# Splitting the adjacency tile loads and their buffer releases from two-slice tiles into single slices

A Trainium2 kernel in raw Bass, reviewed for correctness before it was run.

## The reference

~~~python
import numpy as np
import jax
import jax.numpy as jnp
def _softmax(x, axis=-1):
    return jax.nn.softmax(x, axis=axis)
def _gelu(x):
    return jax.nn.gelu(x, approximate=True)
def _silu(x):
    return jax.nn.silu(x)
def _sigmoid(x):
    return jax.nn.sigmoid(x)
def _layernorm(x, axis=-1, eps=1e-05):
    m = jnp.mean(x, axis=axis, keepdims=True)
    v = jnp.var(x, axis=axis, keepdims=True)
    return (x - m) / jnp.sqrt(v + eps)
def _scatter_add(tgt, idx, src, axis=0):
    return tgt.at[idx].add(src)
def _segment_sum(src, seg, n):
    return jax.ops.segment_sum(src, seg, n)
kernel_name = 'mk_adj_resnorm_d2_adj_r2_38c70a'
def setup_inputs(seed: int=0):
    np.random.seed(seed)
    _w = jnp.asarray
    def _rec_inputs():
        import jax
        import jax.numpy as jnp
        _gk = jax.random.key(seed)
        x = -0.0005207 + 1.001 * jax.random.normal(jax.random.fold_in(_gk, 1), (8192, 128), jnp.float32)
        _a = jax.random.bernoulli(jax.random.fold_in(_gk, 2), 0.00195312, (8192, 8192))
        _a = jnp.logical_or(_a, jnp.eye(8192, dtype=bool))
        _af = _a.astype(jnp.float32)
        _af = _af * jax.random.uniform(jax.random.fold_in(_gk, 3), (8192, 8192), jnp.float32, 0.05, 1)
        adj = _af
        return (x, adj)
    x, adj = _rec_inputs()
    def _L0_gnn_setup():
        import jax, jax.numpy as jnp
        import numpy as np
        N = 8192
        C = 128
        F = 128
        key = jax.random.key(seed)
        k1, k2, k3, k4 = jax.random.split(key, 4)
        X = jax.random.normal(k1, (N, C), dtype=jnp.float32)
        adj = jax.random.uniform(k2, (N, N), dtype=jnp.float32)
        W = jax.random.normal(k3, (C, F), dtype=jnp.float32) * 0.05
        b = jax.random.normal(k4, (F,), dtype=jnp.float32) * 0.05
        return {'X': X, 'adj': adj, 'W': W, 'b': b}
    _L0_gnn_all = _L0_gnn_setup()
    _L0_gnn_in = {k: v for k, v in _L0_gnn_all.items() if k in ('W', 'b')}
    del _L0_gnn_all
    def _L1_gnn_setup():
        import jax, jax.numpy as jnp
        import numpy as np
        EPS = 1e-06
        PN_SCALE = 1.0
        def pair_norm(x):
            x = x - jnp.mean(x, axis=0, keepdims=True)
            rownorm_mean = jnp.sqrt(jnp.mean(jnp.sum(x * x, axis=1) + EPS))
            return PN_SCALE * x / rownorm_mean
        key = jax.random.key(seed)
        k1, k2, k3, k4 = jax.random.split(key, 4)
        N, IN, OUT = (8192, 128, 128)
        x = jax.random.normal(k1, (N, IN), dtype=jnp.float32)
        adj = jax.random.uniform(k2, (N, N), dtype=jnp.float32)
        bound = float(np.sqrt(6.0 / (IN + OUT)))
        weight = jax.random.uniform(k3, (IN, OUT), dtype=jnp.float32, minval=-bound, maxval=bound)
        self_weight = jax.random.uniform(k4, (IN, OUT), dtype=jnp.float32, minval=-bound, maxval=bound)
        return {'x': x, 'adj': adj, 'weight': weight, 'self_weight': self_weight}
    _L1_gnn_all = _L1_gnn_setup()
    _L1_gnn_in = {k: v for k, v in _L1_gnn_all.items() if k in ('weight', 'self_weight')}
    del _L1_gnn_all
    return {'x': x, 'adj': adj, 'L0_gnn_W': _L0_gnn_in['W'], 'L0_gnn_b': _L0_gnn_in['b'], 'L1_gnn_weight': _L1_gnn_in['weight'], 'L1_gnn_self_weight': _L1_gnn_in['self_weight']}
def reference(x, adj, L0_gnn_W, L0_gnn_b, L1_gnn_weight, L1_gnn_self_weight):
    import jax
    import jax.numpy as jnp
    def _L0_gnn_ref(X, adj, W, b):
        import jax, jax.numpy as jnp
        import numpy as np
        N = 8192
        C = 128
        F = 128
        adj_hat = adj + jnp.eye(adj.shape[0], dtype=adj.dtype)
        d_inv_sqrt = 1.0 / jnp.sqrt(jnp.sum(adj_hat, axis=1))
        adj_norm = adj_hat * d_inv_sqrt[:, None] * d_inv_sqrt[None, :]
        out = adj_norm @ (X @ W) + b
        return jax.nn.relu(out)
    def _L1_gnn_ref(x, adj, weight, self_weight):
        import jax, jax.numpy as jnp
        import numpy as np
        EPS = 1e-06
        PN_SCALE = 1.0
        def pair_norm(x):
            x = x - jnp.mean(x, axis=0, keepdims=True)
            rownorm_mean = jnp.sqrt(jnp.mean(jnp.sum(x * x, axis=1) + EPS))
            return PN_SCALE * x / rownorm_mean
        support = x @ weight
        output = support + adj @ support
        output = output + x @ self_weight
        output = jax.nn.relu(output)
        return pair_norm(output)
    x = _layernorm(x + _L0_gnn_ref(x, adj, L0_gnn_W, L0_gnn_b), axis=-1)
    x = _layernorm(x + _L1_gnn_ref(x, adj, L1_gnn_weight, L1_gnn_self_weight), axis=-1)
    return x
_drawn_inputs = setup_inputs
def setup_inputs(seed=0):
    import zlib
    import numpy as np
    out = dict(_drawn_inputs(seed))
    spreads = {}
    factors = {}
    for name, (base, spread) in spreads.items():
        noise = np.random.default_rng([zlib.crc32(name.encode()), seed]).standard_normal(out[name].shape)
        drawn = base * np.exp(spread * noise) if base else spread * noise
        out[name] = jnp.asarray(drawn.astype(out[name].dtype))
    for name, factor in factors.items():
        out[name] = (out[name] * factor).astype(out[name].dtype)
    return out
~~~

## The kernel before

This version passed the check below.

Parts that the change does not touch are left out, as marked.

~~~python
import concourse.bass as bass
from concourse import mybir
from collections import defaultdict, deque
from contextlib import ExitStack
from dataclasses import dataclass, field
@dataclass
class Chunk:
    kind: str
    row: int
    col: int
    q: int
    layers: tuple = ()
    cached: bool = False
    act: bool = False
    summed: bool = False
    stage: int = -1
    tail: int = -1
    buf: str = ""
    load: int = -1
    after: tuple = ()
    freed: tuple = ()
    base: int = -1
    stats: tuple = ()
    visit: int = -1
@dataclass
class Visit:
    row: int
    layers: tuple
    phase: int
    cols: list
# ... lines 31 to 39 left out
def graph_kernel(nc, x, xT, adjT, adjN, W0, b_rows, W1, Wself, out):
    f32 = mybir.dt.float32
    f32r = mybir.dt.float32r
    ACT = mybir.ActivationFunctionType
    ALU = mybir.AluOpType
    AX = mybir.AxisListType
    P = 128
    N = x.shape[0]
    F = x.shape[1]
    assert F == P
    BLK = 1024
    NB = N // BLK
    assert NB == 8
    Q = 4
    JB = 2
    TILE = JB * BLK
    HALF = 512
    H = 2
    G = HALF // P
    BG = BLK // P
    DEEP = 4
    EPS_LN = 1e-5
    EPS_PN = 1e-6
    L0, L1 = 0, 1
    EXTRA = {6: [(4, 5)], 7: [(5, 6), (3, 4)]}
    chunks = []
    visits = []
    def multiply_block(into, row, col, layers, visit, **more):
        for q in range(Q):
            into.append(Chunk("mul", row, col, q, layers=layers, visit=visit, **more))
    def new_visit(row, layers, phase, cols, **more):
        visits.append(Visit(row, layers, phase, cols, **more))
        return len(visits) - 1
    TAIL = 2 * Q
    products = []
    beside = defaultdict(list)
    for k in range(NB):
        sums = []
        for c in range(k + 1, NB):
            for q in range(Q):
                sums.append(Chunk("sum", k, c, q, act=(q % 2 == 0 if k == 0 else q != 3), stage=k))
        kept = [Chunk("keep", k, k, q, stage=k) for q in range(Q)]
        if k == 0:
            chunks += kept + sums
            continue
        first = len(products)
        multiply_block(products, k - 1, k - 1, (L0,), new_visit(k - 1, (L0,), 1, [k - 1], first=(k == 1)),
                       cached=True, stage=k)
        for i in range(k, NB):
            multiply_block(products, i, k - 1, (L0,), new_visit(i, (L0,), 1, [k - 1], first=(k == 1)),
                           summed=True, stage=k)
        for i, c in EXTRA.get(k, ()):
            multiply_block(products, i, c, (L0,), new_visit(i, (L0,), 1, [c]), stage=k)
        for n in range(first, len(products)):
            products[n].tail = n - (len(products) - TAIL)
# ... lines 95 to 101 left out
    for n in range(-Q, len(products)):
        if n >= 0:
            chunks.append(products[n])
        chunks += beside[n]
    def add_visit(row, layers, phase, cols, cached=False, **more):
        v = new_visit(row, layers, phase, cols, **more)
        for c in cols:
            multiply_block(chunks, row, c, layers, v, cached=cached)
    add_visit(NB - 1, (L0,), 2, [NB - 1], cached=True, final=True)
    add_visit(2, (L0,), 2, [3])
# ... lines 112 to 119 left out
    add_visit(7, (L1,), 3, [7, 6, 5, 4, 3, 2, 1, 0], last=True)
    for k in (0, 1):
        add_visit(k, (L1,), 3, list(range(k, -1, -1)), last=True)
    for k in (2, 3, 4, 5):
        add_visit(k, (L1,), 3, list(range(k + 1, -1, -1)), last=True)
    add_visit(6, (L1,), 3, [7, 6, 5, 4, 3, 2, 1, 0], last=True)
    DUAL_ROWS = [v.row for v in visits if v.layers == (L0, L1) and v.final]
    FINAL_ROWS = [v.row for v in visits if v.final]
    LAST_ROWS = [v.row for v in visits if v.last]
    assert sorted(FINAL_ROWS) == sorted(LAST_ROWS) == list(range(NB))
    ORDER = {row: m for m, row in enumerate(FINAL_ROWS)}
    done = [(c.layers[l], c.row, c.col, c.q) for c in chunks if c.kind == "mul" for l in range(len(c.layers))]
    assert len(done) == len(set(done)) == 2 * NB * NB * Q
    after_row0 = next(c for c in chunks if c.stage == 1)
    slices = stats = act_sums = dve_sums = 0
    for chunk in chunks:
        if chunk.kind == "mul":
            chunk.base = slices
            slices += JB
            chunk.stats = tuple(range(stats, stats + len(chunk.layers)))
            stats += len(chunk.layers)
            chunk.freed = ("split", slices)
            visits[chunk.visit].end = slices
        elif chunk.kind == "sum" and chunk.act:
            act_sums += 1
            chunk.freed = ("act", act_sums)
        elif chunk.kind == "sum":
            dve_sums += 1
            chunk.freed = ("dve", dve_sums)
    BORROWED = {"s34": NB - 1, "s56": NB - 1, "z67": 5, "z45": 3, "z23": 1}
    LATE = ("z67", "z45", "z23")
    free_buffers = deque([(f"raw{r}", ()) for r in range(4)] + [(b, ()) for b in BORROWED])
    loads = defaultdict(int)
    phase1_last = {}
    late = False
    for chunk in chunks:
        if chunk.kind == "keep" or chunk.cached:
            continue
        phase = visits[chunk.visit].phase if chunk.kind == "mul" else 1
        if phase == 3 and not late:
            late = True
            free_buffers.extend((b, ("split", chunk.base)) for b in LATE)
        while phase < 3 and free_buffers[0][0] in BORROWED and (
                phase == 2 or chunk.stage > BORROWED[free_buffers[0][0]]):
            free_buffers.popleft()
        chunk.buf, chunk.after = free_buffers.popleft()
        loads[chunk.buf] += 1
        chunk.load = loads[chunk.buf]
        free_buffers.append((chunk.buf, chunk.freed))
        if phase == 1:
            phase1_last[chunk.buf] = chunk.freed
    stat_end = [0] * stats
    for chunk in chunks:
        for s in chunk.stats:
            stat_end[s] = chunk.base + JB
    kept_end = {(c.row, c.q): c.base + JB for c in chunks if c.cached}
    act_sums_of = [sum(1 for c in chunks if c.kind == "sum" and c.act and c.stage <= k) for k in range(NB)]
    free = {0: None, 1: None}
    l0_out = l1_out = dual_out = added_out = turn = 0
    rows_done = 0
    for v in visits:
        v.done = rows_done
        if v.layers == (L0, L1):
            v.sets = {L0: 0, L1: 1}
            turn = 0
        else:
            v.sets = {v.layers[0]: turn}
            turn = 1 - turn
        for l, s in v.sets.items():
            v.waits[l] = free[s]
        if L0 in v.layers:
            if v.final:
                free[v.sets[L0]] = ("row", (rows_done + 1) * 2)
            else:
                l0_out += 1
                free[v.sets[L0]] = ("l0", l0_out)
            if L1 in v.layers:
                dual_out += not v.added
# ... lines 198 to 204 left out
        if v.final:
            rows_done += 1
    mul_chunks = [c for c in chunks if c.kind == "mul"]
    last_chunk = {}
    for n, c in enumerate(mul_chunks):
        last_chunk[c.visit] = n
    def ended(n, ago):
        at = n - ago - 1
        if at < 0:
            return None
        v = mul_chunks[at].visit
        return v if last_chunk[v] == at else None
    place = {id(c): n for n, c in enumerate(mul_chunks)}
    def since_row(n):
        for at in range(n - 1, -1, -1):
            v = mul_chunks[at].visit
            if last_chunk[v] == at and visits[v].final:
                return visits[v].row, n - 1 - at
        return None, -1
    def since_last(n):
        for at in range(n - 1, -1, -1):
            v = mul_chunks[at].visit
            if last_chunk[v] == at and visits[v].last:
                return visits[v], n - 1 - at
        return None, -1
    ctx = ExitStack()
    with ctx:
        def sb(name, shape, dt=f32):
            return ctx.enter_context(nc.sbuf_tensor(name, shape, dt))
        def pb(name):
            return ctx.enter_context(nc.psum_tensor(name, [P, HALF], f32))
        def sem(name):
            return ctx.enter_context(nc.semaphore(name))
        zr = sb("zr", [P, NB * BLK])
        s1 = sb("s1", [P, NB * BLK])
        ux = sb("ux", [P, NB * BLK])
        o1 = sb("o1", [P, NB * BLK])
        raw_own = [sb(f"raw{r}", [P, TILE]) for r in range(4)]
        hi = [sb(f"hi{r}", [P, BLK], f32r) for r in range(DEEP)]
        lo = [sb(f"lo{r}", [P, BLK], f32r) for r in range(DEEP)]
        rhi = [sb(f"rhi{r}", [P, JB * P], f32r) for r in range(DEEP)]
        rlo = [sb(f"rlo{r}", [P, JB * P], f32r) for r in range(DEEP)]
        t1 = sb("t1", [P, HALF])
        t2 = sb("t2", [P, HALF])
# ... lines 249 to 263 left out
        mv = sb("mv", [P, 2])
        xT_blk = s1[:, 0:BLK]
        colsum = s1[:, BLK:2 * BLK]
        rsum = [s1[:, 2 * BLK + r * NB * BG:2 * BLK + (r + 1) * NB * BG] for r in range(2)]
        kept = o1
        raw = {f"raw{r}": raw_own[r][:, :] for r in range(4)}
        raw |= {"s34": s1[:, 3 * BLK:5 * BLK], "s56": s1[:, 5 * BLK:7 * BLK],
                "z67": zr[:, 6 * BLK:8 * BLK], "z45": zr[:, 4 * BLK:6 * BLK], "z23": zr[:, 2 * BLK:4 * BLK]}
        ones = w1
        ost = w0[:, 0:H * NB * 6]
# ... lines 274 to 276 left out
        MEAN, RSTD, TMP, BIAS = (f * (N // P) for f in (6, 7, 8, 9))
        BATCH = NB // 2
        NACT = BATCH + 1
# ... lines 280 to 284 left out
        sums = [pC, pD]
        loaded = {b: sem(f"loaded_{b}") for b in raw}
        kept_in = [sem(f"kept_in{q}") for q in range(Q)]
        consts_in = sem("consts_in")
# ... lines 289 to 294 left out
        slice_multiplied = sem("slice_multiplied")
        act_summed = sem("act_summed")
        dve_summed = sem("dve_summed")
        col_step = sem("col_step")
# ... lines 299 to 327 left out
        fin_sum = sem("fin_sum")
        fin_stats = sem("fin_stats")
        root_step = sem("root_step")
        fin_root = sem("fin_root")
        fin_var = sem("fin_var")
        pn_ready = sem("pn_ready")
        o_normed = sem("o_normed")
        o_turned = sem("o_turned")
        o_added = sem("o_added")
        sum_stats = sem("sum_stats")
        ln_ready = sem("ln_ready")
        act_normed = sem("act_normed")
        dve_normed = sem("dve_normed")
        out_done = sem("out_done")
        raw_free = {"split": slice_split, "act": act_summed, "dve": dve_summed}
        bank_free = {"row": row_summed, "l0": l0_read, "dual": dual_read, "added": dual_added, "l1": l1_read}
        block = ctx.enter_context(nc.Block())
        def half(t, k, h):
            return t[:, k * BLK + h * HALF:k * BLK + (h + 1) * HALF]
        def groups(ap):
            return ap.rearrange("p (g f) -> p g f", f=P)
        def landed(chunk):
            if chunk.kind == "keep" or chunk.cached:
                return kept_in[chunk.q], 16 * (chunk.row + 1)
            return loaded[chunk.buf], 16 * chunk.load
        def slice_of(chunk, j):
            if chunk.kind == "keep" or chunk.cached:
                return kept[:, chunk.q * TILE + j * BLK:chunk.q * TILE + (j + 1) * BLK]
            return raw[chunk.buf][:, j * BLK:(j + 1) * BLK]
        @block.sync
        def _(sp):
            for chunk in chunks:
                if chunk.kind == "keep":
                    if chunk.row > 0:
                        sp.wait_ge(slice_split, kept_end[chunk.row - 1, chunk.q])
                    sp.dma_start(kept[:, chunk.q * TILE:(chunk.q + 1) * TILE],
                                 adjT[chunk.row, chunk.col, chunk.q]).then_inc(kept_in[chunk.q], 16)
                elif chunk.buf:
                    if chunk.after:
                        by, count = chunk.after
                        sp.wait_ge(raw_free[by], count)
                    src = adjN if chunk.kind == "sum" else adjT
                    sp.dma_start(raw[chunk.buf], src[chunk.row, chunk.col, chunk.q]).then_inc(loaded[chunk.buf], 16)
        @block.gpsimd
        def _(pool):
            pool.dma_start(w0[:, :], W0).then_inc(consts_in, 16)
            pool.dma_start(w1[:, :], W1).then_inc(consts_in, 16)
            pool.dma_start(t1[:, 0:P], Wself).then_inc(consts_in, 16)
            pool.dma_start(rows[:, :], b_rows).then_inc(consts_in, 16)
            pool.dma_start(xT_blk, xT[:, 0:BLK]).then_inc(xT_in, 16)
            pool.memset(ident[:, :], 0.0).then_inc(ident_zero, 1)
            pool.wait_ge(ident_zero, 1)
            pool.affine_select(out=ident[:, :], in_=ident[:, :], compare_op=ALU.not_equal, fill=1.0,
                               base=0, pattern=[[-1, P]], channel_multiplier=1).then_inc(ident_ready, 1)
            for k in range(1, NB):
                pool.wait_ge(y_done, k * H)
                pool.dma_start(xT_blk, xT[:, k * BLK:(k + 1) * BLK]).then_inc(xT_in, 16)
            pool.wait_ge(y_done, NB * H)
            pool.wait_ge(sums_closed, NB)
            for b in ("s34", "s56"):
                by, count = phase1_last[b]
                pool.wait_ge(raw_free[by], count)
            for k in FINAL_ROWS:
                pool.dma_start(groups(s1[:, k * BLK:(k + 1) * BLK]),
                               x[k * BLK:(k + 1) * BLK, :].rearrange("(g p) f -> p g f", p=P)).then_inc(x_in[k], 16)
            def store(k):
                pool.dma_start(out[k * BLK:(k + 1) * BLK, :].rearrange("(g p) f -> p g f", p=P),
                               groups(zr[:, k * BLK:(k + 1) * BLK])).then_inc(out_done, 16)
            def store_act(k):
                pool.wait_ge(act_normed, k + 1)
                store(k)
            def store_dve(i):
                pool.wait_ge(dve_normed, i + 1)
                store(i + NACT)
            for k in range(NACT - 1):
                store_act(k)
            for i in range(NB - NACT - 1):
                store_dve(i)
            store_act(NACT - 1)
            store_dve(NB - NACT - 1)
            pool.wait_ge(out_done, 16 * NB)
        @block.scalar
        def _(act):
            S = nc.scalar
            def split_hi(chunk):
                for l, s in zip(chunk.layers, chunk.stats):
                    src = (zr, s1)[l]
                    if l == L0:
                        act.wait_ge(z_ready, chunk.col + 1)
                    else:
                        act.wait_ge(s1_ready, ORDER[chunk.col] * H + chunk.q // 2 + 1)
                    if s >= DEEP:
                        act.wait_ge(slice_multiplied, stat_end[s - DEEP])
                    at = chunk.col * BLK + chunk.q * JB * P
                    S.activation(rhi[s % DEEP][:, :], src[:, at:at + JB * P], ACT.Copy)
                act.wait_ge(*landed(chunk))
                for j in range(JB):
                    n = chunk.base + j
                    if n >= DEEP:
                        act.wait_ge(slice_multiplied, n - DEEP + 1)
                    S.activation(hi[n % DEEP][:, :], slice_of(chunk, j), ACT.Copy).then_inc(hi_ready, 1)
            def sum_rows(chunk):
                act.wait_ge(*landed(chunk))
                for j in range(JB):
                    g = chunk.col * BG + chunk.q * JB + j
                    ins = S.activation(slice_of(chunk, j), slice_of(chunk, j), ACT.Copy,
                                       accum_out=rsum[chunk.row % 2][:, g:g + 1])
                ins.then_inc(act_summed, 1)
            def read_sums(k):
                act.wait_ge(sums_closed, k + 1)
                if k > 0:
                    act.wait_ge(deg_turned, k)
                for h in range(H):
                    ins = S.activation((t1, t2)[h][:, :], sums[h][:, :], ACT.Copy)
                ins.then_inc(sums_read, 1)
            def degree_root(k):
                act.wait_ge(deg_ready, k + 1)
                S.activation(sq[:, :], deg[:, :], ACT.Sqrt).then_inc(deg_root, 1)
            def copy_dual(v):
                act.wait_ge(slice_multiplied, v.end)
                for h in range(H):
                    ins = S.activation(half(o1, v.row, h), acc[v.sets[L1]][h][:, :], ACT.Copy)
                ins.then_inc(dual_read, 1)
            def root_var(k, h):
                g = ORDER[k] * H + h
                act.wait_ge(var_ready, g + 1)
                S.activation(sq[:, 0:G], nw[:, 0:G], ACT.Sqrt).then_inc(var_root, 1)
            def copy_x1T(k, h):
                g = ORDER[k] * H + h
# ... lines 457 to 460 left out
            def norm_x1(k, h):
                g = ORDER[k] * H + h
                act.wait_ge(norm_ready, g + 1)
                for j in range(G):
                    ins = S.activation(half(ux, k, h)[:, j * P:j * P + P], (pA, pB)[h][:, j * P:j * P + P], ACT.Identity,
                                       bias=nbias[:, h * G + j:h * G + j + 1], scale=rstd[:, h * G + j:h * G + j + 1])
                ins.then_inc(x1_ready, 1)
            def copy_s1(k, h):
                act.wait_ge(s1_made, ORDER[k] * H + h + 1)
# ... lines 470 to 474 left out
            def after_rows(n):
                row, at = since_row(n)
                if row is None:
                    return
                if at == 3:
                    root_var(row, 0)
# ... lines 481 to 488 left out
                if at == 7:
                    copy_x1T(row, 1)
                    copy_s1(row, 1)
            for chunk in chunks:
                if chunk is after_row0:
                    degree_root(0)
                if chunk.kind == "sum":
                    if chunk.act:
                        sum_rows(chunk)
                    if chunk.stage == 0 and chunk.col == 1 and chunk.q == 2:
                        read_sums(0)
                if chunk.kind != "mul":
                    continue
                n = place[id(chunk)]
                split_hi(chunk)
                v = ended(n, 0)
                if v is not None and visits[v].layers == (L0, L1) and not visits[v].added:
                    copy_dual(visits[v])
                after_rows(n)
                if chunk.stage > 0 and chunk.tail == 2:
                    read_sums(chunk.stage)
                if chunk.stage > 0 and chunk.tail == 5:
                    degree_root(chunk.stage)
                v, at = since_last(n)
                if at == 1:
# ... lines 514 to 524 left out
            def norm_groups(k, js):
                for j in js:
                    zg = zr[:, k * BLK + j * P:k * BLK + (j + 1) * P]
                    ins = S.activation(zg, zg, ACT.Identity, bias=s1[:, BIAS + k * BG + j:BIAS + k * BG + j + 1],
                                       scale=s1[:, RSTD + k * BG + j:RSTD + k * BG + j + 1])
                return ins
            def last_norm(k):
                norm_groups(k, range(BG)).then_inc(act_normed, 1)
# ... lines 533 to 553 left out
        def _(dve):
            V = nc.vector
            class Chain:
                def __init__(self, s, base):
                    self.s, self.base, self.count = s, base, 0
                def __call__(self, ins):
                    self.count += 1
                    ins.then_inc(self.s, 1)
                    dve.wait_ge(self.s, self.base + self.count)
            V.memset(pick[:, :].bitcast(f32), 0.0).then_inc(pick_zero, 1)
            dve.wait_ge(pick_zero, 1)
            V.memset(pick[:, NB - 1:NB].bitcast(f32), 1.0).then_inc(setup, 1)
            dve.wait_ge(consts_in, 64)
            V.tensor_add(wsum[:, :], w1[:, :], t1[:, 0:P]).then_inc(setup, 1)
            def split_lo(chunk):
                for j in range(JB):
                    n = chunk.base + j
                    dve.wait_ge(hi_ready, n + 1)
                    if j == 0:
                        at = chunk.col * BLK + chunk.q * JB * P
                        for l, s in zip(chunk.layers, chunk.stats):
                            V.tensor_sub(rlo[s % DEEP][:, :], (zr, s1)[l][:, at:at + JB * P],
                                         rhi[s % DEEP][:, :].bitcast(f32))
                    V.tensor_sub(lo[n % DEEP][:, :], slice_of(chunk, j),
                                 hi[n % DEEP][:, :].bitcast(f32)).then_inc(slice_split, 1)
            def sum_rows(chunk):
                dve.wait_ge(*landed(chunk))
                g = chunk.col * BG + chunk.q * JB
                V.tensor_reduce(rsum[chunk.row % 2][:, g:g + JB],
                                raw[chunk.buf].rearrange("p (g j) -> p g j", g=JB),
                                AX.X, ALU.add).then_inc(dve_summed, 1)
            def sum_kept(chunk):
                k, q = chunk.row, chunk.q
                dve.wait_ge(*landed(chunk))
                if q == 0:
                    if k > 0:
                        dve.wait_ge(sums_closed, k)
                    V.tensor_add(colsum, slice_of(chunk, 0), slice_of(chunk, 1)).then_inc(col_step, 1)
                    return
                for j in range(JB):
                    dve.wait_ge(col_step, k * (JB * Q - 1) + q * JB + j - 1)
                    V.tensor_add(colsum, colsum, slice_of(chunk, j)).then_inc(col_step, 1)
            def newton(step, r, v, tmp):
                step(V.tensor_mul(tmp, r, r))
                step(V.tensor_mul(tmp, tmp, v))
                step(V.tensor_scalar(tmp, tmp, -0.5, 1.5, ALU.mult, ALU.add))
            DEG_STEPS = 6
            def degree(k):
                if k < NB - 1:
                    dve.wait_ge(act_summed, act_sums_of[k])
                    dve.wait_ge(dve_summed, sum(1 for c in chunks if c.kind == "sum" and not c.act and c.stage <= k))
                    V.tensor_reduce(own[:, :], rsum[k % 2][:, (k + 1) * BG:].rearrange("p (c g) -> p g c", g=BG),
                                    AX.X, ALU.add).then_inc(deg_step, 1)
                else:
                    V.memset(own[:, :], 0.0).then_inc(deg_step, 1)
                dve.wait_ge(deg_step, k * DEG_STEPS + 1)
                dve.wait_ge(deg_turned, k + 1)
                V.scalar_tensor_tensor(deg[:, :], own[:, :], 1.0, pA[:, 0:BG], ALU.add, ALU.add).then_inc(deg_ready, 1)
            def make_z(k):
                step = Chain(deg_step, k * DEG_STEPS + 1)
                dve.wait_ge(deg_root, k + 1)
                dk = d[:, k * BG:(k + 1) * BG]
                for b, rows in (("z23", (2, 3)), ("z45", (4, 5)), ("z67", (6, 7))):
                    if k in rows:
                        by, count = phase1_last[b]
                        dve.wait_ge(raw_free[by], count)
                step(V.reciprocal(dk, sq[:, :]))
                newton(step, dk, deg[:, :], nw[:, :])
                step(V.tensor_mul(dk, dk, nw[:, :]))
                for h in range(H):
                    dve.wait_ge(y_done, k * H + (h + 1))
                    last = V.tensor_mul(groups(half(zr, k, h)), groups((pA, pB)[h][:, :]),
                                        d[:, k * BG + h * G:k * BG + (h + 1) * G].unsqueeze(2).to_broadcast([P, G, P]))
                last.then_inc(z_ready, 1)
                assert step.count + 1 == DEG_STEPS
            def add_visit_up(v):
                dve.wait_ge(slice_multiplied, v.end)
                for h in range(H):
                    u, a = half(ux, v.row, h), acc[v.sets[L0]][h][:, :]
                    ins = V.tensor_copy(u, a) if v.first else V.tensor_add(u, u, a)
                ins.then_inc(l0_read, 1)
            def moments(step, six, mean, var, tmp):
                V.tensor_add(mean, six[:, :, 1], six[:, :, 4])
                V.tensor_sub(tmp, six[:, :, 1], six[:, :, 4])
                step(V.tensor_add(var, six[:, :, 2], six[:, :, 5]))
                V.tensor_scalar_mul(mean, mean, 0.5)
                V.scalar_tensor_tensor(tmp, tmp, 0.25, tmp, ALU.mult, ALU.mult)
                step(V.tensor_scalar(var, var, 1.0 / P, EPS_LN, ALU.mult, ALU.add))
                return V.tensor_add(var, var, tmp)
            SUM_STEPS, STATS_STEPS, ROOT_STEPS = 4, 3, 5
            UPD_STEPS = SUM_STEPS + STATS_STEPS + ROOT_STEPS
            def sum_row(v):
# ... lines 646 to 652 left out
                for h in range(H):
                    ins = V.tensor_add((t1, t2)[h][:, :], half(ux, v.row, h), acc[v.sets[L0]][h][:, :])
                    ins.then_inc(row_summed, 1)
            def update_sum(k, h):
                g = ORDER[k] * H + h
# ... lines 658 to 665 left out
                step(V.scalar_tensor_tensor(p, p, 0.0, half(s1, k, h), ALU.max, ALU.add))
                assert step.count == SUM_STEPS, step.count
            def update_stats(k, h):
                g = ORDER[k] * H + h
# ... lines 670 to 674 left out
                moments(step, st[:, :, :], mean[:, :], nw[:, 0:G], deg[:, G:2 * G]).then_inc(var_ready, 1)
                assert step.count == STATS_STEPS, step.count
            def update_norm(k, h):
                g = ORDER[k] * H + h
# ... lines 679 to 686 left out
                V.scalar_tensor_tensor(nbias[:, h * G:(h + 1) * G], mean[:, :], -1.0, r,
                                       ALU.mult, ALU.mult).then_inc(norm_ready, 1)
                assert step.count == ROOT_STEPS, step.count
            def add_self(k, h):
                g = ORDER[k] * H + h
                dve.wait_ge(s1_made, g + 1)
                if k in DUAL_ROWS:
                    v = next(v for v in visits if v.row == k and v.layers == (L0, L1) and v.final)
                    dve.wait_ge(dual_added if v.added else dual_read, v.out)
                    ins = V.tensor_add(half(o1, k, h), half(o1, k, h), pD[:, :])
                else:
                    ins = V.tensor_copy(half(o1, k, h), pD[:, :])
                ins.then_inc(self_added, 1)
            def add_l1(v):
                dve.wait_ge(slice_multiplied, v.end)
# ... lines 702 to 705 left out
            def add_dual(v):
                dve.wait_ge(slice_multiplied, v.end)
                dve.wait_ge(dual_read, max(w.out for w in visits if w.layers == (L0, L1) and w.row == v.row and not w.final))
                for h in range(H):
                    last = V.tensor_add(half(o1, v.row, h), half(o1, v.row, h), acc[v.sets[L1]][h][:, :])
# ... lines 711 to 717 left out
            def after_rows(n):
                row, at = since_row(n)
                if row is None:
                    return
                if at == 0:
                    v = visits[mul_chunks[n - 1].visit]
# ... lines 724 to 737 left out
                if at == 7:
                    add_self(row, 1)
            for chunk in chunks:
                if chunk is after_row0:
                    degree(0)
                    make_z(0)
                if chunk.kind == "sum":
                    if not chunk.act:
                        sum_rows(chunk)
                    continue
                if chunk.kind == "keep":
                    sum_kept(chunk)
                    continue
                n = place[id(chunk)]
                split_lo(chunk)
                v = ended(n, 1)
                if v is not None and L0 in visits[v].layers and not visits[v].final:
                    add_visit_up(visits[v])
                if v is not None and visits[v].layers == (L1,) and not visits[v].last:
                    add_l1(visits[v])
                after_rows(n)
                if chunk.stage > 0 and chunk.tail == 4:
                    degree(chunk.stage)
                if chunk.stage > 0 and chunk.tail == 6:
                    make_z(chunk.stage)
                v, at = since_last(n)
                if at == 0:
# ... lines 765 to 781 left out
            def add_x1(k):
# ... lines 783 to 785 left out
                for h in range(H):
                    dve.wait_ge(o_added, k * H + (h + 1))
                    for j in range(h * G, (h + 1) * G):
                        at = k * (BG * 6) + j * 6
                        last = V.bn_stats(s1[:, at:at + 6], zr[:, k * BLK + j * P:k * BLK + (j + 1) * P])
                last.then_inc(sum_stats, 1)
            root = Chain(root_step, 0)
            for b in range(2):
# ... lines 794 to 797 left out
                def spot(first):
                    return s1[:, first + at:first + at + size]
                var = d[:, at:at + size]
                moments(root, s1[:, 6 * at:6 * (at + size)].rearrange("p (g t) -> p g t", t=6), spot(MEAN), var,
# ... lines 802 to 811 left out
            for k in range(NACT, NB):
                for j in range(BG):
                    zg = zr[:, k * BLK + j * P:k * BLK + (j + 1) * P]
                    last = V.tensor_scalar(zg, zg, s1[:, RSTD + k * BG + j:RSTD + k * BG + j + 1],
                                           s1[:, BIAS + k * BG + j:BIAS + k * BG + j + 1], ALU.mult, ALU.add)
                last.then_inc(dve_normed, 1)
        @block.tensor
        def _(pe):
            T = nc.tensor
            closed = [0]
            def add_sums(chunk, n):
                pe.wait_ge(sums_read, closed[0])
                to = pick[:, NB - 1 - chunk.row:NB - 1 - chunk.row + P]
                for h in range(H):
                    for mov in (hi, lo):
                        last = T.matmul(sums[h][:, :], to, mov[n % DEEP][:, h * HALF:(h + 1) * HALF],
                                        start=False, stop=False, skip_group_check=True)
                return last
            def multiply(chunk):
                v = visits[chunk.visit]
                opens = chunk.base == v.end - len(v.cols) * Q * JB
                for j in range(JB):
                    n = chunk.base + j
                    pe.wait_ge(slice_split, n + 1)
                    end = n == v.end - 1
                    for l, s in zip(chunk.layers, chunk.stats):
                        banks = acc[v.sets[l]]
                        if opens and j == 0 and v.waits[l]:
                            pe.wait_ge(bank_free[v.waits[l][0]], v.waits[l][1])
                        a, b = rhi[s % DEEP][:, j * P:(j + 1) * P], rlo[s % DEEP][:, j * P:(j + 1) * P]
                        for h in range(H):
                            part = slice(h * HALF, (h + 1) * HALF)
                            T.matmul(banks[h][:, :], a, hi[n % DEEP][:, part], start=(opens and j == 0), stop=False,
                                     skip_group_check=True)
                            T.matmul(banks[h][:, :], a, lo[n % DEEP][:, part], start=False, stop=False,
                                     skip_group_check=True)
                        for h in range(H):
                            part = slice(h * HALF, (h + 1) * HALF)
                            last = T.matmul(banks[h][:, :], b, hi[n % DEEP][:, part], start=False, stop=end,
                                            skip_group_check=True)
                    if chunk.summed:
                        last = add_sums(chunk, n)
                    last.then_inc(slice_multiplied, 1)
            def close_sums(k):
                pe.wait_ge(col_step, (k + 1) * (JB * Q - 1))
                to = pick[:, NB - 1 - k:NB - 1 - k + P].bitcast(f32)
                for h in range(H):
# ... lines 859 to 870 left out
            def first_product(k):
                pe.wait_ge(deg_ready, k + 1)
                pe.wait_ge(xT_in, k * 16 + 16)
                for h in range(H):
# ... lines 875 to 878 left out
                    last.then_inc(y_done, 1)
            def turn(src, dst):
                for j in range(G):
                    last = T.transpose(dst[:, j * P:j * P + P], src[:, j * P:j * P + P], ident[:, :])
# ... lines 883 to 939 left out
def kernel(x, adj, L0_gnn_W, L0_gnn_b, L1_gnn_weight, L1_gnn_self_weight):
# ... lines 941 to 963 left out
    args = [nc.dram_tensor(f"in_{name}", a.shape, f32, kind="ExternalInput").ap() for name, a in arrays.items()]
    out = nc.dram_tensor("out", (n, f), f32, kind="ExternalOutput").ap()
# ... lines 966 to 969 left out
~~~

## The change

Each adjacency tile of 2048 columns used to be loaded by one DMA, and its buffer was handed back only when both 1024-column slices had been consumed. The new version issues one DMA per slice, so ScalarE can start on the first slice before the second arrives. The DMA queue can also refill the first half of a buffer as soon as that half has been split or summed. The release counts, the landed counts and the row-sum counts are rewritten per slice to match.

~~~diff
--- before.py
+++ after.py
@@ -137,16 +137,16 @@
             chunk.base = slices
             slices += JB
             chunk.stats = tuple(range(stats, stats + len(chunk.layers)))
             stats += len(chunk.layers)
-            chunk.freed = ("split", slices)
+            chunk.freed = tuple(("split", chunk.base + j + 1) for j in range(JB))
             visits[chunk.visit].end = slices
         elif chunk.kind == "sum" and chunk.act:
-            act_sums += 1
-            chunk.freed = ("act", act_sums)
+            act_sums += JB
+            chunk.freed = tuple(("act", act_sums - JB + j + 1) for j in range(JB))
         elif chunk.kind == "sum":
             dve_sums += 1
-            chunk.freed = ("dve", dve_sums)
+            chunk.freed = (("dve", dve_sums),) * JB
     BORROWED = {"s34": NB - 1, "s56": NB - 1, "z67": 5, "z45": 3, "z23": 1}
     LATE = ("z67", "z45", "z23")
     free_buffers = deque([(f"raw{r}", ()) for r in range(4)] + [(b, ()) for b in BORROWED])
     loads = defaultdict(int)
@@ -157,9 +157,9 @@
             continue
         phase = visits[chunk.visit].phase if chunk.kind == "mul" else 1
         if phase == 3 and not late:
             late = True
-            free_buffers.extend((b, ("split", chunk.base)) for b in LATE)
+            free_buffers.extend((b, (("split", chunk.base),) * JB) for b in LATE)
         while phase < 3 and free_buffers[0][0] in BORROWED and (
                 phase == 2 or chunk.stage > BORROWED[free_buffers[0][0]]):
             free_buffers.popleft()
         chunk.buf, chunk.after = free_buffers.popleft()
@@ -172,9 +172,9 @@
     for chunk in chunks:
         for s in chunk.stats:
             stat_end[s] = chunk.base + JB
     kept_end = {(c.row, c.q): c.base + JB for c in chunks if c.cached}
-    act_sums_of = [sum(1 for c in chunks if c.kind == "sum" and c.act and c.stage <= k) for k in range(NB)]
+    act_sums_of = [sum(JB for c in chunks if c.kind == "sum" and c.act and c.stage <= k) for k in range(NB)]
     free = {0: None, 1: None}
     l0_out = l1_out = dual_out = added_out = turn = 0
     rows_done = 0
     for v in visits:
@@ -345,12 +345,12 @@
         def half(t, k, h):
             return t[:, k * BLK + h * HALF:k * BLK + (h + 1) * HALF]
         def groups(ap):
             return ap.rearrange("p (g f) -> p g f", f=P)
-        def landed(chunk):
+        def landed(chunk, j):
             if chunk.kind == "keep" or chunk.cached:
                 return kept_in[chunk.q], 16 * (chunk.row + 1)
-            return loaded[chunk.buf], 16 * chunk.load
+            return loaded[chunk.buf], 16 * (JB * (chunk.load - 1) + j + 1)
         def slice_of(chunk, j):
             if chunk.kind == "keep" or chunk.cached:
                 return kept[:, chunk.q * TILE + j * BLK:chunk.q * TILE + (j + 1) * BLK]
             return raw[chunk.buf][:, j * BLK:(j + 1) * BLK]
@@ -362,13 +362,16 @@
                         sp.wait_ge(slice_split, kept_end[chunk.row - 1, chunk.q])
                     sp.dma_start(kept[:, chunk.q * TILE:(chunk.q + 1) * TILE],
                                  adjT[chunk.row, chunk.col, chunk.q]).then_inc(kept_in[chunk.q], 16)
                 elif chunk.buf:
-                    if chunk.after:
-                        by, count = chunk.after
-                        sp.wait_ge(raw_free[by], count)
                     src = adjN if chunk.kind == "sum" else adjT
-                    sp.dma_start(raw[chunk.buf], src[chunk.row, chunk.col, chunk.q]).then_inc(loaded[chunk.buf], 16)
+                    for j in range(JB):
+                        if chunk.after:
+                            by, count = chunk.after[j]
+                            sp.wait_ge(raw_free[by], count)
+                        part = slice(j * BLK, (j + 1) * BLK)
+                        sp.dma_start(raw[chunk.buf][:, part],
+                                     src[chunk.row, chunk.col, chunk.q][:, part]).then_inc(loaded[chunk.buf], 16)
         @block.gpsimd
         def _(pool):
             pool.dma_start(w0[:, :], W0).then_inc(consts_in, 16)
             pool.dma_start(w1[:, :], W1).then_inc(consts_in, 16)
@@ -384,9 +387,9 @@
                 pool.dma_start(xT_blk, xT[:, k * BLK:(k + 1) * BLK]).then_inc(xT_in, 16)
             pool.wait_ge(y_done, NB * H)
             pool.wait_ge(sums_closed, NB)
             for b in ("s34", "s56"):
-                by, count = phase1_last[b]
+                by, count = phase1_last[b][-1]
                 pool.wait_ge(raw_free[by], count)
             for k in FINAL_ROWS:
                 pool.dma_start(groups(s1[:, k * BLK:(k + 1) * BLK]),
                                x[k * BLK:(k + 1) * BLK, :].rearrange("(g p) f -> p g f", p=P)).then_inc(x_in[k], 16)
@@ -419,21 +422,21 @@
                     if s >= DEEP:
                         act.wait_ge(slice_multiplied, stat_end[s - DEEP])
                     at = chunk.col * BLK + chunk.q * JB * P
                     S.activation(rhi[s % DEEP][:, :], src[:, at:at + JB * P], ACT.Copy)
-                act.wait_ge(*landed(chunk))
                 for j in range(JB):
+                    act.wait_ge(*landed(chunk, j))
                     n = chunk.base + j
                     if n >= DEEP:
                         act.wait_ge(slice_multiplied, n - DEEP + 1)
                     S.activation(hi[n % DEEP][:, :], slice_of(chunk, j), ACT.Copy).then_inc(hi_ready, 1)
             def sum_rows(chunk):
-                act.wait_ge(*landed(chunk))
                 for j in range(JB):
+                    act.wait_ge(*landed(chunk, j))
                     g = chunk.col * BG + chunk.q * JB + j
                     ins = S.activation(slice_of(chunk, j), slice_of(chunk, j), ACT.Copy,
                                        accum_out=rsum[chunk.row % 2][:, g:g + 1])
-                ins.then_inc(act_summed, 1)
+                    ins.then_inc(act_summed, 1)
             def read_sums(k):
                 act.wait_ge(sums_closed, k + 1)
                 if k > 0:
                     act.wait_ge(deg_turned, k)
@@ -576,16 +579,16 @@
                                          rhi[s % DEEP][:, :].bitcast(f32))
                     V.tensor_sub(lo[n % DEEP][:, :], slice_of(chunk, j),
                                  hi[n % DEEP][:, :].bitcast(f32)).then_inc(slice_split, 1)
             def sum_rows(chunk):
-                dve.wait_ge(*landed(chunk))
+                dve.wait_ge(*landed(chunk, JB - 1))
                 g = chunk.col * BG + chunk.q * JB
                 V.tensor_reduce(rsum[chunk.row % 2][:, g:g + JB],
                                 raw[chunk.buf].rearrange("p (g j) -> p g j", g=JB),
                                 AX.X, ALU.add).then_inc(dve_summed, 1)
             def sum_kept(chunk):
                 k, q = chunk.row, chunk.q
-                dve.wait_ge(*landed(chunk))
+                dve.wait_ge(*landed(chunk, JB - 1))
                 if q == 0:
                     if k > 0:
                         dve.wait_ge(sums_closed, k)
                     V.tensor_add(colsum, slice_of(chunk, 0), slice_of(chunk, 1)).then_inc(col_step, 1)
@@ -614,9 +617,9 @@
                 dve.wait_ge(deg_root, k + 1)
                 dk = d[:, k * BG:(k + 1) * BG]
                 for b, rows in (("z23", (2, 3)), ("z45", (4, 5)), ("z67", (6, 7))):
                     if k in rows:
-                        by, count = phase1_last[b]
+                        by, count = phase1_last[b][-1]
                         dve.wait_ge(raw_free[by], count)
                 step(V.reciprocal(dk, sq[:, :]))
                 newton(step, dk, deg[:, :], nw[:, :])
                 step(V.tensor_mul(dk, dk, nw[:, :]))
~~~

## The check

The check is the build for the chip, then a run in the instruction-level simulator with its race detector on. The run must end, and the outputs must be finite and agree with the reference within bounds. The ways it can end:

A. it passes
B. a data race: two accesses to the same memory (SBUF, PSUM or DRAM) that nothing orders, a PSUM bank conflict among them
C. a semaphore race: a wait that different increments can meet, or an increment or clear that is not ordered with a wait and can change what the wait sees
D. deadlock or hang: instructions wait on each other for ever, whether the build finds the cycle, the simulator stops, or the run times out
E. NaN or inf turns up in an output or on the way
F. wrong values: finite, but they differ from the reference by more than the check allows
G. a read of memory that was never written or still holds another tile's data, or an access out of bounds
H. the build refuses the kernel: no space, an operand or instruction that the hardware rules do not allow, or a check of the builder such as low-precision accumulation
I. the chip stops the program with an error

## The review, before the run

**Load semaphores (least trust).** `loaded[b]` is one semaphore per buffer. Before the change it had one DMA in flight at a time. The next load waited on `raw_free`, and the consumer that raised `raw_free` had waited for the previous load, itself or through the ScalarE copy that it follows. Now SP issues two DMAs into the same buffer, both with `.then_inc(loaded[chunk.buf], 16)`. The consumer of the first slice waits for `16 * (JB * (chunk.load - 1) + j + 1)`.

The first use is sum chunk (row 0, col 1, q 0) in `raw0`, with `load = 1` and `after = ()`. SP issues half 0 and half 1 back to back with no wait between them. ScalarE's `sum_rows` then waits for `loaded_raw0 >= 16`.

Two unordered DMAs can each add 16, so half 1 alone can meet that wait, or a mix of partial increments from both. The Trainium skill's DMA page says completion is not FIFO per issuing engine. It also says a shared semaphore can pass its threshold before the earlier DMA has fully landed, and asks for one semaphore per in-flight slot. Issue order on the sync queue therefore does not close this.

The second-slice wait is weak too. Once half 0 is released by `("split", base + 1)` or the first `act_summed` increment, SP may issue half 0 of load L+1. Half 1 of load L may still be in flight, because nothing that released half 0 waited for it. With the semaphore at 32(L-1)+16, the new half 0 can raise it to 32L. That meets `landed(chunk, 1)` of load L.

The rest of the kernel avoids this pattern. `kept_in` has one semaphore per q and is reloaded only after `slice_split`. `x_in[k]` is one per row. `xT_in` is serialized by `y_done`. `consts_in` and `out_done` are waited on only at their full totals. Only `loaded` now has intermediate thresholds with several DMAs outstanding.

**Release counts.** For a mul chunk, half j is free at `slice_split >= base + j + 1`. The DVE subtraction that raises it reads both the raw slice and `hi`, so ScalarE's read is also done. Safe.

For ScalarE sums, `act_sums += JB` matches the `then_inc` now inside the loop. The counts for the two halves are `act_sums - 1` and `act_sums`. `act_sums_of` sums JB per chunk, so `degree` still waits for all of them. Safe.

VectorE sums still increment once per chunk, and `freed` repeats the same count for both halves. `degree` counts 1 per chunk. Safe.

**DVE readers of raw.** `sum_rows` waits on `landed(chunk, JB - 1)`, the total of both halves. For a VectorE sum chunk, neither half is refilled until `dve_summed`, so that threshold needs both DMAs. `split_lo` relies on `hi_ready`, so it inherits ScalarE's weak wait.

**Borrowed regions.** `phase1_last[b][-1]` takes the later half's count, so both pool's x loads into `s1` and `make_z` writing `zr` still wait for the whole buffer. The `LATE` entries repeat the same count for both halves.

**Kept tiles.** `landed` ignores j for them, and the full-tile DMA is unchanged.

**Deadlock.** SP waits for weaker or equal conditions than before, in the same order, so no new cycle appears.

**Shapes and numerics.** `src[row, col, q][:, part]` and `raw[buf][:, part]` are both [128, 1024] fp32. Arithmetic is unchanged. PSUM banks and the `start` flags are untouched.

If the simulator completed same-queue DMAs in order and its detector accepted that, the values would be right. A detector that treats DMA completions as unordered should object at ScalarE's first `landed(chunk, 0)` wait, either as a semaphore race or as the read of raw it fails to order.

Chances: A 10%, B 7%, C 78%, D 1%, E 0.5%, F 1%, G 1.5%, H 0.5%, I 0.5%.

Forecast: C.

## The result

The version failed with a semaphore race.

~~~text
SemaphoreRace: Activation (I-2152) waits for semaphore $100 loaded_raw0 >= 16, which can be met by SP (I-56) (incremented it to 16) and also by SP (I-57) (incremented it to 32): on hardware the wait may pass after either.
~~~

## The repair

A later version passed the same check. Against the failing version:

~~~diff
--- before.py
+++ after.py
@@ -277,19 +277,19 @@
         MEAN, RSTD, TMP, BIAS = (f * (N // P) for f in (6, 7, 8, 9))
         BATCH = NB // 2
         NACT = BATCH + 1
         acc = [[pb(f"acc{s}{h}") for h in range(H)] for s in range(2)]
         pA = pb("pA")
         pB = pb("pB")
         pC = pb("pC")
         pD = pb("pD")
         sums = [pC, pD]
-        loaded = {b: sem(f"loaded_{b}") for b in raw}
+        loaded = {(b, j): sem(f"loaded_{b}_{j}") for b in raw for j in range(JB)}
         kept_in = [sem(f"kept_in{q}") for q in range(Q)]
         consts_in = sem("consts_in")
         ident_zero = sem("ident_zero")
         ident_ready = sem("ident_ready")
         pick_zero = sem("pick_zero")
         setup = sem("setup")
         hi_ready = sem("hi_ready")
         slice_split = sem("slice_split")
         slice_multiplied = sem("slice_multiplied")
@@ -343,19 +343,19 @@
         bank_free = {"row": row_summed, "l0": l0_read, "dual": dual_read, "added": dual_added, "l1": l1_read}
         block = ctx.enter_context(nc.Block())
         def half(t, k, h):
             return t[:, k * BLK + h * HALF:k * BLK + (h + 1) * HALF]
         def groups(ap):
             return ap.rearrange("p (g f) -> p g f", f=P)
         def landed(chunk, j):
             if chunk.kind == "keep" or chunk.cached:
                 return kept_in[chunk.q], 16 * (chunk.row + 1)
-            return loaded[chunk.buf], 16 * (JB * (chunk.load - 1) + j + 1)
+            return loaded[chunk.buf, j], 16 * chunk.load
         def slice_of(chunk, j):
             if chunk.kind == "keep" or chunk.cached:
                 return kept[:, chunk.q * TILE + j * BLK:chunk.q * TILE + (j + 1) * BLK]
             return raw[chunk.buf][:, j * BLK:(j + 1) * BLK]
         @block.sync
         def _(sp):
             for chunk in chunks:
                 if chunk.kind == "keep":
                     if chunk.row > 0:
@@ -364,19 +364,19 @@
                                  adjT[chunk.row, chunk.col, chunk.q]).then_inc(kept_in[chunk.q], 16)
                 elif chunk.buf:
                     src = adjN if chunk.kind == "sum" else adjT
                     for j in range(JB):
                         if chunk.after:
                             by, count = chunk.after[j]
                             sp.wait_ge(raw_free[by], count)
                         part = slice(j * BLK, (j + 1) * BLK)
                         sp.dma_start(raw[chunk.buf][:, part],
-                                     src[chunk.row, chunk.col, chunk.q][:, part]).then_inc(loaded[chunk.buf], 16)
+                                     src[chunk.row, chunk.col, chunk.q][:, part]).then_inc(loaded[chunk.buf, j], 16)
         @block.gpsimd
         def _(pool):
             pool.dma_start(w0[:, :], W0).then_inc(consts_in, 16)
             pool.dma_start(w1[:, :], W1).then_inc(consts_in, 16)
             pool.dma_start(t1[:, 0:P], Wself).then_inc(consts_in, 16)
             pool.dma_start(rows[:, :], b_rows).then_inc(consts_in, 16)
             pool.dma_start(xT_blk, xT[:, 0:BLK]).then_inc(xT_in, 16)
             pool.memset(ident[:, :], 0.0).then_inc(ident_zero, 1)
             pool.wait_ge(ident_zero, 1)
@@ -574,26 +574,27 @@
                     dve.wait_ge(hi_ready, n + 1)
                     if j == 0:
                         at = chunk.col * BLK + chunk.q * JB * P
                         for l, s in zip(chunk.layers, chunk.stats):
                             V.tensor_sub(rlo[s % DEEP][:, :], (zr, s1)[l][:, at:at + JB * P],
                                          rhi[s % DEEP][:, :].bitcast(f32))
                     V.tensor_sub(lo[n % DEEP][:, :], slice_of(chunk, j),
                                  hi[n % DEEP][:, :].bitcast(f32)).then_inc(slice_split, 1)
             def sum_rows(chunk):
-                dve.wait_ge(*landed(chunk, JB - 1))
+                for j in range(JB):
+                    dve.wait_ge(*landed(chunk, j))
                 g = chunk.col * BG + chunk.q * JB
                 V.tensor_reduce(rsum[chunk.row % 2][:, g:g + JB],
                                 raw[chunk.buf].rearrange("p (g j) -> p g j", g=JB),
                                 AX.X, ALU.add).then_inc(dve_summed, 1)
             def sum_kept(chunk):
                 k, q = chunk.row, chunk.q
-                dve.wait_ge(*landed(chunk, JB - 1))
+                dve.wait_ge(*landed(chunk, 0))
                 if q == 0:
                     if k > 0:
                         dve.wait_ge(sums_closed, k)
                     V.tensor_add(colsum, slice_of(chunk, 0), slice_of(chunk, 1)).then_inc(col_step, 1)
                     return
                 for j in range(JB):
                     dve.wait_ge(col_step, k * (JB * Q - 1) + q * JB + j - 1)
                     V.tensor_add(colsum, colsum, slice_of(chunk, j)).then_inc(col_step, 1)
             def newton(step, r, v, tmp):
~~~

## Which parts matter

Each of these was run through the same check:

- only the part of the repair at lines 583 to 583 (from `dve.wait_ge(*landed(chunk, JB - 1))`) of the failing version: failed with a semaphore race, as before
- only the part of the repair at lines 590 to 590 (from `dve.wait_ge(*landed(chunk, JB - 1))`) of the failing version: failed with a semaphore race, as before
- the repair without its part at lines 583 to 583 (from `dve.wait_ge(*landed(chunk, JB - 1))`) of the failing version: passed the check
- the repair without its part at lines 590 to 590 (from `dve.wait_ge(*landed(chunk, JB - 1))`) of the failing version: passed the check

## Why

**The fault.** The change issues two DMAs per tile where there was one. Both raise the same semaphore, through `.then_inc(loaded[chunk.buf], 16)` inside `for j in range(JB):`. The new `landed` then hands out a threshold halfway up: `16 * (JB * (chunk.load - 1) + j + 1)`.

**How the message arises.** The chunk list opens with the four `keep` chunks of row 0. The first sum chunk follows: row 0, column 1, q 0. It takes the first free buffer, `raw0`, with `load = 1` and `after = ()`, so SP issues both halves with no wait between them.

Stage 0 sets `act` for even q, so ScalarE sums this chunk. For `j = 0` it waits for 16 * (2 * 0 + 0 + 1) = 16 on `loaded_raw0`. VectorE's sums wait only for `landed(chunk, JB - 1)`, a multiple of 32, so this is the only wait for 16 on that semaphore.

In the message, SP (I-56) takes the semaphore to 16 and SP (I-57) to 32. These are the first two increments, so they are the two halves of this load. Nothing orders I-57 after ScalarE's wait, so the wait can pass after either.

The same design is weak once more, though no message shows it. Unless VectorE sums this tile, half 0 of the next load can be released by its own half's consumer, while half 1 of this load may still be in flight. Its increments could then complete the count of 32 * load. Not run.

**The repair.** Three lines act together:
- `loaded = {(b, j): sem(f"loaded_{b}_{j}") for b in raw for j in range(JB)}`
- `return loaded[chunk.buf, j], 16 * chunk.load`
- the increment on `loaded[chunk.buf, j]`

Half j of load L+1 waits on `chunk.after[j]`, a count reached only after a wait for half j of load L, made by the consumer or by the ScalarE copy that it follows. The first phase 3 load of a `LATE` buffer waits instead on a split count that VectorE raises after `make_z` has waited for the buffer's last phase 1 release. So each semaphore has at most one DMA outstanding, and only load L can take it to 16 * L. This cures the race and does not merely silence the checker.

The two VectorE edits did not remove it. Each alone failed as before, and the repair passed with either one of them left out. The edit in `sum_kept` changes nothing, since `landed` ignores `j` for kept tiles. The repair without both, and the three acting lines one by one, are not run.

**The edit in VectorE's `sum_rows`.** Without it, VectorE waits only for half 1's semaphore and then reads both halves, yet that run passed. No output shows why the checker accepted it. It may take same-queue DMAs as ordered, but that is not settled. By the Trainium skill's page "DMA: Bandwidth & Descriptors", an increment lands only after all earlier writes of its DMA engine. That would cover half 0 if both halves use the same 16 engines in the same way. The explicit wait does not depend on this and is the safer form.

## On a chip

It would probably do harm on a chip, though nothing was run there. The Trainium skill's page "DMA: Bandwidth & Descriptors" says each DMA's count arrives engine by engine, so early increments of half 1 can fill up the 16 while some engines' share of half 0 is missing. It reports stale partitions on trn2 from two in-flight DMAs on one semaphore, and here ScalarE would sum or split such stale data.

## The review in hindsight

The forecast was right. The deciding step was to take `raw0` at its first use, see `after = ()`, and put two increments of 16 against a wait for 16. Comparing `loaded` with `kept_in`, `xT_in` and `consts_in` showed that, in the printed code, only `loaded` has an intermediate threshold with several DMAs outstanding.

One statement is too broad: "so half 1 alone can meet that wait". The page it cites says an engine's semaphore increment lands only after all that engine's earlier writes. Both halves are [128, 1024] transfers, which by that page's rule spread over 16 engines. On that account half 1 would not finish whole ahead of half 0. The harmful case is the review's other one, a mix of partial increments from both halves.

The second hazard it worked out, half 0 of load L+1 completing the count for half 1 of load L, follows from the counts, but no run shows it. The same holds for its clearing of VectorE's wait for the total.

## What to carry to other kernels

When one DMA is split into several, recount every wait on its completion semaphore. A threshold below the total of all increments in flight can be met by the wrong transfer, even when one queue issued them all. Give each separately awaited part its own semaphore, and check that the next DMA on it is issued only after a wait for the last one has passed, so that one DMA on it is outstanding at a time. Changing VectorE's waits alone did not help here: the waits on both halves in its `sum_rows`, without the split semaphores, failed as before, since ScalarE's wait for the halfway count was still there.
